# A change to a kernel

A Trainium2 kernel in raw Bass. Each change is traced through the code before it is run; then its result is given, and at the end why.

## The kernel

This version passes the check below. Parts that the changes do not touch are left out, as marked.

~~~python
import numpy as np
from contextlib import ExitStack
import concourse.bass as bass
from concourse import mybir
F32 = mybir.dt.float32
I32 = mybir.dt.int32
ALU = mybir.AluOpType
ACT = mybir.ActivationFunctionType
AX = mybir.AxisListType
P = 128
D = 128
H = 4
SUB = 4
TILE = P * SUB
# ... lines 15 to 20 stand in the diff
CH = P // H
HID = 256
HD = 64
# ... lines 24 to 31 left out
class Phase:
# ... lines 33 to 45 left out
    def sb(self, name, shape, dt=F32):
        return self.stack.enter_context(self.nc.sbuf_tensor(self.name + name, shape, dt))
    def ps(self, name, shape, dt=F32):
        return self.stack.enter_context(self.nc.psum_tensor(self.name + name, shape, dt))
    def sem(self, name):
        s = self.stack.enter_context(self.nc.semaphore(self.name + name))
        self.used.append(s)
        return s
    def sbs(self, name, shape, dt=F32, n=K):
        return [self.sb(f"{name}{k}", shape, dt) for k in range(n)]
    def sems(self, name, n=K):
        return [self.sem(f"{name}{k}") for k in range(n)]
# ... lines 58 to 61 left out
def edge_span(row, n, parts):
    return row[:, bass.ds(n * TILE, TILE)].to_broadcast([parts, TILE])
def broadcast_rows(sp, dst, src, done):
    sp.dma_start(dst, src.to_broadcast([P, dst.shape[1]])).then_inc(done, 16)
def wait_alone(eng, sem, value, own):
    eng.wait_ge(sem, value)
    eng.sem_inc(own, 1)
def gather(pool, out, table, index):
    return pool.indirect_dma_start(out=out, out_offset=None, in_=table,
                                   in_offset=bass.IndirectOffsetOnAxis(ap=index, axis=0))
# ... lines 72 to 79 left out
class Norm:
    def __init__(self, m, name, apart=False, ring=K):
# ... lines 82 to 85 left out
        self.stats_done, self.own, self.mv_done = (m.sem(f"{name}_{n}") for n in ("stats_done", "own", "mv_done"))
# ... lines 87 to 91 left out
    def moments(self, dve, k, done):
        dve.wait_ge(self.stats_done, done)
        dve.sem_inc(self.own, 1)
# ... lines 95 to 97 left out
    def root(self, act, k, done, eps):
# ... lines 99 to 103 left out
    def invert(self, dve, k, done):
# ... lines 105 to 118 left out
def past(eng, sem, value):
    if not isinstance(value, int) or value > 0:
        eng.wait_ge(sem, value)
# ... lines 122 to 167 left out
def gine_edges(nc, g):
    N, flat, F = g.NTE, g.EP // P, 2 * K
    fills = g.NP // (TILE * K)
    with Phase(nc, "gine_edges_") as m:
        idx = g.idx
# ... lines 173 to 176 left out
        hs, ea, rows = m.sbs("hs", [P, SUB, D], n=F), m.sbs("ea", [P, SUB, D], n=6), m.sbs("rows", [P, TILE])
        keep, sumT = m.sbs("keep", [P, TILE], n=4), m.sbs("sumT", [P, TILE], n=3)
        turned, msgT, back = ([m.ps(f"{n}{j}", [P, TILE]) for j in range(2)] for n in ("turned", "msgT", "back"))
        norm = Norm(m, "norm")
        src_in, dst_in, rows_in, steps, idx_made, keep_made, stored = (
            m.sem(n) for n in ("src_in", "dst_in", "rows_in", "steps", "idx_made", "keep_made", "stored"))
        ea_in, keep_in, own = m.sems("ea_in", 6), m.sems("keep_in", 4), m.sem("own")
# ... lines 184 to 187 left out
        h_made, turned_done, msgT_made, scanned, back_done, rows_made = (
            m.sem(n) for n in ("h_made", "turned_done", "msgT_made", "scanned", "back_done", "rows_made"))
        with nc.Block() as block:
# ... lines 191 to 212 left out
            def _(pool):
# ... lines 214 to 220 left out
                def place(n):
# ... lines 222 to 289 left out
            def _(act):
# ... lines 291 to 297 left out
                def relu(n):
# ... lines 299 to 306 left out
def gine_mlp(nc, g):
# ... lines 308 to 310 left out
    with Phase(nc, "gine_mlp_") as m:
# ... lines 312 to 317 left out
        turned, hid, y = ([m.ps(f"{n}{j}", [P, TILE]) for j in range(2)] for n in ("turned", "hid", "y"))
# ... lines 319 to 323 left out
        h_made, s_made, turned_done, sT_made, hid_done, hidT_made, y_done, yT_made, y_measured = (
            m.sem(n) for n in ("h_made", "s_made", "turned_done", "sT_made", "hid_done", "hidT_made", "y_done", "yT_made", "y_measured"))
        own, steps, y_root, mv_ready = m.sem("own"), m.sem("steps"), m.sem("y_root"), m.sem("mv_ready")
        with nc.Block() as block:
# ... lines 328 to 431 left out
            def _(act):
# ... lines 433 to 439 left out
                def copy_turned(k, i):
                    n = i * NB + k
                    act.wait_ge(turned_done, n + 1)
                    past(act, hid_done, n + 1 - RING)
                    act.activation(sT[k % RING][:, :], turned[k % 2][:, :], ACT.Copy).then_inc(sT_made, 1)
# ... lines 445 to 454 left out
def gine_finish(nc, g):
    nb = g.NTN // NB
    with Phase(nc, "gine_finish_") as m:
# ... lines 458 to 460 left out
        beta, beta_in, shifted_made, own = m.sb("beta", [P, SUB, D]), m.sem("beta_in"), m.sem("shifted_made"), m.sem("own")
        rows = [m.ps(f"rows{j}", [P, SUB, D]) for j in range(RING)]
        edge_row, edge_made = m.sb("edge_row", [P, g.NTE, 2, 16], I32), m.sem("edge_made")
        norm = Norm(m, "norm", apart=True)
        tile_in, out = m.sems("tile_in"), m.sems("out")
        cleared, ident_made, eps_set = (m.sem(n) for n in ("cleared", "ident_made", "eps_set"))
        bT_made, rows_done, x1_made, h1_made = (m.sem(n) for n in ("bT_made", "rows_done", "x1_made", "h1_made"))
        with nc.Block() as block:
# ... lines 469 to 487 left out
            def _(pool):
                make_identity(pool, ident, ident_made, cleared)
                pool.wait_ge(beta_in, 16 * SUB)
                def add_beta(k, i):
                    r, n = k % RING, i * NB + k
                    wait_alone(pool, x1_made, n + 1, own)
                    past(pool, out[r], 16 * turns(k, i))
                    pool.tensor_tensor(hx[r][:, :, 1, :], x1[r][:, :, :], beta[:, :, :], ALU.add).then_inc(shifted_made, 1)
                pool.iota(edge_row[:, :, :, :], pattern=[[TILE, g.NTE], [1, 2], [0, 16]], base=g.NP + 2, channel_multiplier=SUB).then_inc(edge_made, 1)
                for n in range(g.NTN):
                    add_beta(n % NB, n // NB)
                    if n == 0:
                        wait_alone(pool, edge_made, 1, own)
                    e, s = n // 2, n % 2
                    scatter_last(pool, g.POS[:, :], g.idx[:, e, 10 + s:11 + s], edge_row[:, e, s, :], g.NP - 1).then_inc(g.placed, 16)
                pool.wait_ge(g.placed, 32 * g.NTN)
# ... lines 504 to 532 left out
            def _(act):
                act.wait_ge(eps_set, 1)
                def batch_norm(k, i):
# ... lines 536 to 538 left out
                    act.activation(bT[r][:, :], yT[r][:, :], ACT.Identity, bias=g.bn_shift[:, :], scale=g.bn_scale[:, :]).then_inc(bT_made, 1)
# ... lines 540 to 548 left out
class Masks:
    def __init__(self, nc, name, stack, J):
        sb = lambda n, shape: stack.enter_context(nc.sbuf_tensor(f"{name}{n}", shape, F32))
# ... lines 552 to 555 left out
    def load(self, sp, g, done):
        for b, table in enumerate((g.KEEP, g.KEEPN)):
# ... lines 558 to 561 left out
    def make(self, dve, loaded, steps, lead_made, turned, row):
        dve.wait_ge(loaded, 8 * 16)
        for b in range(2):
            order = slice(None, None, -1) if b else slice(None)
            dve.tensor_tensor_scan(self.lead[b][:, order], self.keep[b][:, order], self.keep[b][:, order], 1.0, ALU.mult, ALU.mult).then_inc(lead_made, 1)
            dve.wait_ge(turned, b + 1)
            dve.tensor_copy(self.whole[:, b, :], row(b)).then_inc(steps, 1)
            dve.wait_ge(steps, b + 1)
            dve.tensor_scalar(self.wholecut[:, b, :], self.whole[:, b, :], -1.0, BIG, ALU.add, ALU.mult)
    def turn(self, pe, lead_made, ident, turned, row):
        for b in range(2):
            pe.wait_ge(lead_made, b + 1)
            pe.matmul(row(b), self.lead[b][:, self.end(b):self.end(b) + 1], ident[:, :], start=True, stop=True).then_inc(turned, 1)
def conv_logits(nc, g, layer):
    N = g.NTE
    spread = layer == 1
    tile = (lambda j: N - 1 - j) if spread else (lambda j: j)
    cols = lambda j: slice(tile(j) * TILE, (tile(j) + 1) * TILE)
    each, R, X, L, Q, S = 64 if spread else 128, 6 if spread else 5, 5, 3 if spread else 2, 2, 3
    node = lambda d: layer * N + d
    with Phase(nc, f"conv_logits{layer}_") as m:
        ident, att = m.sb("ident", [P, P]), m.sb("att", [D, H, 32])
        wl, wsum = m.sb("wl", [D, H * D]), m.sb("wsum", [D, H * D])
# ... lines 585 to 591 stand in the diff
        logit = [m.sbs(f"logit{j}_", [P, TILE], n=L) for j in range(2)]
        x2, h3, eps = m.sbs("x2", [P, SUB, D], n=X), m.sbs("h3", [P, SUB, D], n=Q), m.sb("eps", [P, 1])
        norm = Norm(m, "norm", ring=X)
        x2_in, x3_out, h3_out, h3_made, x3_made = m.sems("x2_in", X), m.sems("x3_out", X), m.sems("h3_out", Q), m.sem("h3_made"), m.sem("x3_made")
        hsT_ps, hdT_ps = m.ps("hsT_ps", [P, TILE]), m.ps("hdT_ps", [P, TILE])
# ... lines 597 to 602 stand in the diff
        mask_row = lambda b: dots[b][0:1, 0:P]
        masks_in, mask_steps, lead_made, lead_turned = (m.sem(n) for n in ("masks_in", "mask_steps", "lead_made", "lead_turned"))
        turned_done, hd_turned, hdT_made, diff_made, mean_step = (
            m.sem(n) for n in ("turned_done", "hd_turned", "hdT_made", "diff_made", "mean_step"))
        z_done, sloped_made = ([m.sem(f"{n}{j}") for j in range(2)] for n in ("z_done", "sloped_made"))
        leaky_made, dots_done, logit_made = ([m.sem(f"{n}{j}") for j in range(2)] for n in ("leaky_made", "dots_done", "logit_made"))
        with nc.Block() as block:
            @block.sync
            def _(sp):
# ... lines 612 to 615 left out
                sp.wait_ge(att_set, 1)
                with nc.allow_non_contiguous_dma("a column of each head"):
                    sp.dma_start(att[:, :, 0:1], att_in.rearrange("d (h o) -> d h o", o=1)).then_inc(weights_in, 16)
# ... lines 619 to 626 stand in the diff
                def store_logits(j):
                    for c in range(2):
                        sp.wait_ge(logit_made[c], j + 1)
# ... lines 630 to 638 left out
                sweep(N, [(0, load if spread else store_rows), (3, store_logits), (4, store_node), (0, load_x2)])
# ... lines 640 to 646 left out
                if not spread:
                    for r in range(R):
                        sp.wait_ge(hdx_out[r], 16 * len(range(r, N, R)))
            @block.gpsimd
            def _(pool):
                make_identity(pool, ident, ident_made, cleared)
                def add_mlp_row(d):
                    wait_alone(pool, h3_made, d + 1, own)
# ... lines 655 to 665 stand in the diff
                        else:
# ... lines 667 to 673 stand in the diff
                pe.wait_ge(weights_made, 1)
                g.masks.turn(pe, lead_made, ident, lead_turned, mask_row)
                def turn(j):
                    if spread:
                        pe.wait_ge(hd_in[j % 4], 16 * (j // 4 + 1))
                    else:
                        pe.wait_ge(rows_in[j % R], rows0[j % R] + each * (j // R + 1))
                    past(pe, diff_made, j)
                    for s in range(SUB):
                        last = pe.transpose(hdT_ps[:, s * P:(s + 1) * P], hd[j % 4][:, s, :] if spread else hdx[j % R][:, s, 0, :], ident[:, :])
                    if spread:
                        last.then_inc(hd_turned, 1)
                        pe.wait_ge(rows_in[j % R], rows0[j % R] + each * (j // R + 1))
                    for s in range(SUB):
                        last = pe.transpose(hsT_ps[:, s * P:(s + 1) * P], hs[j % R][:, s, :], ident[:, :])
                    last.then_inc(turned_done, 1)
                def z_self(j):
                    pe.wait_ge(hdT_made, j + 1)
                    for h in range(H):
                        past(pe, leaky_made[1], H * (j - 1) + h + 1)
                        pe.matmul(z[h][:, :], wsum[:, h * D:(h + 1) * D], hdT[j % 3][:, :],
# ... lines 695 to 714 left out
            def _(act):
                def copy_dst(j):
                    act.wait_ge(turned_done, j + 1)
                    past(act, z_done[0], H * (j - 2))
                    past(act, diff_made, j - 2)
                    act.activation(hdT[j % 3][:, :], hdT_ps[:, :], ACT.Copy).then_inc(hdT_made, 1)
                def slope(c):
                    def step(j):
                        for h in range(H):
# ... lines 724 to 726 left out
                            act.activation(sloped[(H * (2 * j + c) + h) % S][:, :], z[h][:, :], ACT.Copy, scale=SLOPE).then_inc(sloped_made[c], 1)
# ... lines 728 to 739 left out
                sweep(N, [(1, slope(0)), (2, normalize), (2, copy_dots(1))] + ([] if spread else [(0, copy_dst)]) +
                      [(0, lambda d: norm.root(act, d % X, d + 1, eps)), (1, slope(1)), (1, copy_dots(0))])
            @block.vector
            def _(dve):
                if spread:
                    dve.memset(hdT[2][:, 0:1], 0.0).then_inc(tail_set, 1)
# ... lines 746 to 762 left out
                dve.tensor_scalar(g.wmean[:, :], g.wmean[:, :], 1.0 / H, None, ALU.mult)
                g.masks.make(dve, masks_in, mask_steps, lead_made, lead_turned, mask_row)
# ... lines 765 to 776 stand in the diff
                    dve.wait_ge(hdT_made, j + 1)
                    dve.tensor_tensor(g.diffT[:, cols(j)], hsT_ps[:, :], hdT[j % 3][:, :],
                                      ALU.subtract).then_inc(diff_made, 1)
# ... lines 780 to 797 left out
                sweep(N, [(1, leak(0)), (0, node_moments)] + ([(0, spread_dst)] if spread else []) + [(0, diff), (1, leak(1))] +
                      [(1, lambda d: norm.scales(dve, d % X, d + 1))] + ([] if spread else [(2, add_mlp_row)]))
def edge_softmax(nc, g, layer, self_loops, share, spread=0):
    J = g.EP // CH
    with Phase(nc, f"edge_softmax{layer}_") as m:
# ... lines 803 to 808 left out
        loaded, cleared, ident_made, steps, turn_done, diff_done, exp_done, asked, alpha_made, alpha_out = (
            m.sem(n) for n in ("loaded", "cleared", "ident_made", "steps", "turn_done", "diff_done", "exp_done", "asked", "alpha_made", "alpha_out"))
# ... lines 811 to 813 left out
        with nc.Block() as block:
# ... lines 815 to 826 left out
            def _(dve):
                count, turned = [0], [0]
                def step(instruction):
                    count[0] += 1
                    instruction.then_inc(steps, 1)
                    dve.wait_ge(steps, count[0])
                def turn():
                    dve.sem_inc(asked, 1)
                    turned[0] += 1
                    dve.wait_ge(turn_done, turned[0])
# ... lines 837 to 892 left out
            def _(pe):
# ... lines 894 to 903 left out
                if spread:
# ... lines 905 to 910 left out
def conv_aggregate(nc, g, layer):
    N, final = g.NTE, layer == 1
    bias_in, gamma_in, beta_in = g.conv_norms[layer]
    flat = lambda t: t[:, :, :].rearrange("p a d -> p (a d)")
    with Phase(nc, f"conv_aggregate{layer}_") as m:
        ident, eps, nought, avg = m.sb("ident", [P, P]), m.sb("eps", [P, 1]), m.sb("nought", [P, 1]), m.sb("avg", [D, D])
        gamma, row, bias, centred = m.sb("gamma", [P, D]), m.sb("row", [P, TILE]), m.sb("bias", [D, 1]), m.sb("centred", [D, 1])
        keep, alpha, weighed = m.sbs("keep", [P, TILE], n=3), m.sbs("alpha", [P, H, TILE], n=3), m.sbs("weighed", [P, H, TILE], n=2)
        sumT, sumB, hdT = m.sbs("sumT", [P, TILE], n=2), m.sbs("sumB", [P, TILE], n=2), m.sbs("hdT", [P, TILE], n=2)
        hd, xd = m.sbs("hd", [P, SUB, D], n=3), m.sbs("xd", [P, SUB, D], n=3) if final else None
        base, scaled, res = m.sbs("base", [P, SUB, D], n=4), m.sbs("scaled", [P, SUB, D], n=2), m.sbs("res", [P, SUB, D], n=3)
# ... lines 922 to 928 stand in the diff
        norm = Norm(m, "norm", apart=True, ring=3) if final else None
        keep_in, alpha_in, hd_in, xd_in = m.sems("keep_in", 3), m.sems("alpha_in", 3), m.sems("hd_in", 3), m.sems("xd_in", 3)
        h_stored, x_stored, own = m.sems("h_stored", 2), m.sems("x_stored", 2), m.sem("own")
        cleared, ident_made, set_once, weights_in, mean_done, centred_made, pos_copied = (
            m.sem(n) for n in ("cleared", "ident_made", "set_once", "weights_in", "mean_done", "centred_made", "pos_copied"))
        weighed_made, part_done, scanned, sumB_made, hd_turned, hdT_made, o_done = (
            m.sem(n) for n in ("weighed_made", "part_done", "scanned", "sumB_made", "hd_turned", "hdT_made", "o_done"))
        squared, std_made, rstd_made, scaled_made, base_made, res_made, h_made, x_made, masked, inverted = (
            m.sem(n) for n in ("squared", "std_made", "rstd_made", "scaled_made", "base_made", "res_made", "h_made", "x_made", "masked", "inverted"))
        with nc.Block() as block:
            @block.sync
            def _(sp):
# ... lines 941 to 945 left out
                def load(n):
# ... lines 947 to 952 left out
                    sp.dma_start(hd[n % 3][:, :, :], node_rows(g.H2, g.NTN + n) if final else rows(0)).then_inc(hd_in[n % 3], 16)
# ... lines 954 to 956 left out
                    sp.dma_start(keep[n % 3][:, :], edge_span(g.KEEP, n, P)).then_inc(keep_in[n % 3], 16)
                def store(n):
                    sp.wait_ge(h_made, n + 1)
                    sp.dma_start(node_rows(g.H3 if final else g.H2, g.NTN + n), h_out[n % 2][:, :, :]).then_inc(h_stored[n % 2], 16)
# ... lines 961 to 969 left out
            def _(pool):
# ... lines 971 to 973 left out
                def await_weighed(n):
                    wait_alone(pool, weighed_made, H * (n + 1), own)
                def make_base(n):
                    past(pool, res_made, n - 3)
                    wait_alone(pool, hd_in[n % 3], 16 * (n // 3 + 1), own)
                    if final:
                        wait_alone(pool, xd_in[n % 3], 16 * (n // 3 + 1), own)
                    pool.tensor_tensor(flat(base[n % 4]), flat(hd[n % 3]), flat(xd[n % 3]) if final else row[:, :], ALU.add).then_inc(base_made, 1)
# ... lines 982 to 989 left out
                    pool.wait_ge(res_made, n + 1)
                    past(pool, x_stored[n % 2], 16 * (n // 2))
                    pool.tensor_tensor(flat(x_out[n % 2]), flat(res[n % 3]), row[:, :], ALU.add).then_inc(x_made, 1)
# ... lines 993 to 1003 stand in the diff
                pe.wait_ge(ident_made, 2)
                pe.wait_ge(weights_in, 16 * (2 + SUB))
                pe.matmul(hd_ps[0][:, 0:1], avg[:, :], bias[:, :], start=True, stop=True).then_inc(mean_done, 1)
# ... lines 1007 to 1013 left out
                def turn_dst(n):
                    pe.wait_ge(hd_in[n % 3], 16 * (n // 3 + 1))
                    past(pe, hdT_made, n + 1 - T)
                    for s in range(SUB):
                        last = pe.transpose(hd_ps[n % T][:, s * P:(s + 1) * P], hd[n % 3][:, s, :], ident[:, :])
                    last.then_inc(hd_turned, 1)
                def combine(n):
                    past(pe, scaled_made, n - 3)
                    pe.wait_ge(hdT_made, n + 1)
                    pe.wait_ge(sumB_made, n + 1)
                    for s in range(SUB):
                        pe.matmul(o[n % 4][:, s, :], sumB[n % 2][:, s * P:(s + 1) * P], ident[:, :], start=True, stop=False)
                        last = pe.matmul(o[n % 4][:, s, :], hdT[n % 2][:, s * P:(s + 1) * P], g.wmean[:, :], start=False, stop=True)
                    last.then_inc(o_done, 1)
                sweep(N, [(2, combine), (1, turn_dst), (0, project)])
            @block.scalar
            def _(act):
                act.wait_ge(set_once, 2)
                act.wait_ge(centred_made, 1)
                def copy_dst(n):
                    act.wait_ge(hd_turned, n + 1)
                    past(act, o_done, n - 1)
                    act.activation(hdT[n % 2][:, :], hd_ps[n % T][:, :], ACT.Copy).then_inc(hdT_made, 1)
# ... lines 1037 to 1040 left out
                def square(n):
                    act.wait_ge(o_done, n + 1)
# ... lines 1043 to 1046 left out
                def root(n):
                    act.wait_ge(squared, n + 1)
                    past(act, rstd_made, n - 1)
                    act.activation(std[n % 2][:, :], power[n % 2][:, :], ACT.Sqrt, bias=eps[:, :], scale=1.0 / D).then_inc(std_made, 1)
# ... lines 1051 to 1060 left out
                steps = [(2, square), (2, root), (1, copy_dst), (1, add_bias)]
# ... lines 1062 to 1067 left out
            def _(dve):
# ... lines 1069 to 1087 left out
                def scale(n):
# ... lines 1089 to 1111 left out
                sweep(N, [(3, scale), (0, weigh), (1, scan)] + ([(5, last_stats), (6, last_scales)] if final else []))
def conv_nodes(nc, g, layer, final):
    nb = g.NTN // NB
# ... lines 1115 to 1117 left out
    with Phase(nc, f"conv_nodes{layer}_") as m:
# ... lines 1119 to 1122 left out
        h = m.sbs("h", [P, SUB, D])
        x = m.sbs("x", [P, SUB, D]) if final else None
        hT = m.sbs("hT", [P, TILE], n=2)
        base, scaled = (m.sbs(n, [P, SUB, D]) for n in ("base", "scaled"))
# ... lines 1127 to 1137 stand in the diff
        cleared, ident_made, set_once, weights_in, bias_step, wmean_step = (
            m.sem(n) for n in ("cleared", "ident_made", "set_once", "weights_in", "bias_step", "wmean_step"))
        turned_done, hT_made, o_done, base_made = (m.sem(n) for n in ("turned_done", "hT_made", "o_done", "base_made"))
        squared, std_made, rstd_made = (m.sem(n) for n in ("squared", "std_made", "rstd_made"))
        scaled_made, sum_made, all_made = (m.sem(n) for n in ("scaled_made", "sum_made", "all_made"))
        own = m.sem("own")
# ... lines 1144 to 1146 left out
        with nc.Block() as block:
            @block.sync
            def _(sp):
# ... lines 1150 to 1160 left out
                def load(k, i):
                    r, n = k % RING, i * NB + k
                    rows = lambda c: g.HX[bass.ds(n * TILE, TILE), c, :].rearrange("(p a) d -> p a d", p=P)
                    sp.dma_start(h[r][:, :, :], node_rows(g.H2, n) if final else rows(0)).then_inc(tile_in[r], 16)
                    if final:
                        sp.dma_start(x[r][:, :, :], rows(1)).then_inc(tile_in[r], 16)
                def freed(k, i):
                    sp.wait_ge(base_made, i * NB + k + 1)
                    sp.wait_ge(o_done, i * NB + k + 1)
                def store(k, i):
                    r, n = k % RING, i * NB + k
                    sp.wait_ge(sum_made if final else all_made, n + 1)
                    sp.dma_start(node_rows(g.X2 if final else g.H2, n), res[r][:, :, :]).then_inc(out[r], 16)
# ... lines 1174 to 1177 left out
            def _(pool):
                make_identity(pool, ident, ident_made, cleared)
                pool.wait_ge(weights_in, 16 * n_weights)
                def make_base(k, i):
                    r, n = k % RING, i * NB + k
                    past(pool, sum_made, n + 1 - RING)
                    wait_alone(pool, tile_in[r], n_in * (turns(k, i) + 1), own)
# ... lines 1185 to 1197 stand in the diff
                pe.wait_ge(bias_step, 3)
                pe.wait_ge(wmean_step, 4)
                if final:
# ... lines 1201 to 1208 left out
                def turn(k, i):
                    r, n = k % RING, i * NB + k
                    pe.wait_ge(tile_in[r], n_in * (turns(k, i) + 1))
                    past(pe, hT_made, n - 1)
                    for a in range(SUB):
                        last = pe.transpose(turned[k % 2][:, a * P:(a + 1) * P], h[r][:, a, :], ident[:, :])
                    last.then_inc(turned_done, 1)
                def project(k, i):
# ... lines 1217 to 1223 left out
                    pe.wait_ge(hT_made, n + 1)
                    for a in range(SUB):
                        last = pe.matmul(o[:, a, :], hT[k % 2][:, a * P:(a + 1) * P], wmean[:, :],
                                         start=False, stop=True, skip_group_check=True)
                    last.then_inc(o_done, 1)
                sweep(g.NTN, [(lag, at(step)) for lag, step in [(0, turn), (1, project)]])
            @block.vector
            def _(dve):
# ... lines 1232 to 1246 left out
                if final:
                    dve.memset(square_ones[:, :], 1.0).then_inc(set_once, 1)
                    dve.wait_ge(set_once, 2)
                    for j in range(2):
# ... lines 1251 to 1261 stand in the diff
                def scale(k, i):
                    r, n = k % RING, i * NB + k
# ... lines 1264 to 1272 left out
                def finish(k, i):
                    r, n = k % RING, i * NB + k
# ... lines 1275 to 1281 stand in the diff
                act.wait_ge(set_once, 1)
                if final:
                    act.wait_ge(preloaded, 1)
                    act.activation(bias_rows[:, :], flat(o_ps[0]), ACT.Copy).then_inc(preloaded, 1)
                    act.wait_ge(preloaded, 2)
                def preload(k, i):
# ... lines 1288 to 1290 left out
                def copy_turned(k, i):
                    n = i * NB + k
                    act.wait_ge(turned_done, n + 1)
                    past(act, o_done, n - 1)
                    act.activation(hT[k % 2][:, :], turned[k % 2][:, :], ACT.Copy).then_inc(hT_made, 1)
                def square(k, i):
                    r, n = k % RING, i * NB + k
                    act.wait_ge(o_done, n + 1)
# ... lines 1299 to 1302 left out
                def root(k, i):
# ... lines 1304 to 1306 left out
                    act.activation(std[r][:, :], power[r][:, :], ACT.Sqrt, bias=eps[:, :], scale=1.0 / D).then_inc(std_made, 1)
                def relu(k, i):
                    r, n = k % RING, i * NB + k
# ... lines 1310 to 1316 stand in the diff
    flat = lambda t: t[:, :, :].rearrange("p a d -> p (a d)")
    with Phase(nc, "gat_logits_") as m:
        ident, eps = m.sb("ident", [P, P]), m.sb("eps", [P, 1])
        a_rows, product, wa = m.sb("a_rows", [P, 2, HID]), m.sb("product", [D, 2, HID]), m.sb("wa", [D, 2, H])
        hs, hd, hdT = m.sbs("hs", [P, SUB, D]), m.sbs("hd", [P, SUB, D], n=4), m.sbs("hdT", [P, TILE], n=2)
        logit, logit_dst = m.sbs("logit", [H, TILE], n=2), m.sbs("logit_dst", [H, TILE], n=2)
        x3, h4, total = m.sbs("x3", [P, SUB, D], n=8), m.sbs("h4", [P, SUB, D], n=4), m.sbs("total", [P, SUB, D], n=4)
        hsT_ps, hdT_ps = ([m.ps(f"{n}{j}", [P, TILE]) for j in range(2)] for n in ("hsT_ps", "hdT_ps"))
        e_ps, d_ps = [m.ps(f"e_ps{j}", [H, TILE]) for j in range(2)], m.ps("d_ps", [H, TILE])
        norm = Norm(m, "norm")
        rows_in, rows0 = g.gathered, g.begin(g.gathered, 64, N, 7)
        hd_in = m.sems("hd_in", 4)
        x_in, h4_out, total_out, logit_out, own = m.sems("x_in", 8), m.sems("h4_out", 4), m.sems("total_out", 4), m.sems("logit_out", 2), m.sem("own")
        cleared, ident_made, weights_in, product_made, weights_made, eps_set = (
            m.sem(n) for n in ("cleared", "ident_made", "weights_in", "product_made", "weights_made", "eps_set"))
        turned_done, hdT_made, hsT_made, e_done, d_done, logit_dst_made, logit_made = (
            m.sem(n) for n in ("turned_done", "hdT_made", "hsT_made", "e_done", "d_done", "logit_dst_made", "logit_made"))
# ... lines 1334 to 1336 left out
        with nc.Block() as block:
            @block.sync
            def _(sp):
# ... lines 1340 to 1346 left out
                def load_dst(n):
                    past(sp, turned_done, n - 3)
                    sp.dma_start(hd[n % 4][:, :, :], node_rows(g.H3, M + n)).then_inc(hd_in[n % 4], 16)
# ... lines 1350 to 1369 left out
            def _(pool):
                make_identity(pool, ident, ident_made, cleared)
                for n in range(N):
                    if n >= 7:
                        wait_alone(pool, turned_done, n - 6, own)
                    for s in range(SUB):
                        gather(pool, hs[n % 7][:, s, :], g.H3[:, :], g.idx[:, n, 12 + s:13 + s]).then_inc(rows_in[n % 7], 16)
            @block.tensor
            def _(pe):
# ... lines 1379 to 1381 left out
                def turn(n):
                    pe.wait_ge(rows_in[n % 7], rows0[n % 7] + 64 * (n // 7 + 1))
                    pe.wait_ge(hd_in[n % 4], 16 * (n // 4 + 1))
# ... lines 1385 to 1390 left out
                    last.then_inc(turned_done, 1)
                def score(n):
                    pe.wait_ge(hdT_made, n + 1)
# ... lines 1394 to 1396 left out
                    pe.matmul(d_ps[:, :], wa[:, 1, :], hdT[n % 2][:, :], start=True, stop=True).then_inc(d_done, 1)
# ... lines 1398 to 1402 left out
            def _(act):
                act.wait_ge(eps_set, 1)
                def copy_dst(n):
                    act.wait_ge(turned_done, n + 1)
                    past(act, d_done, n - 1)
                    act.activation(hdT[n % 2][:, :], hdT_ps[n % 2][:, :], ACT.Copy).then_inc(hdT_made, 1)
# ... lines 1409 to 1422 left out
            def _(dve):
# ... lines 1424 to 1431 left out
                def copy_src(n):
                    dve.wait_ge(turned_done, n + 1)
# ... lines 1434 to 1451 left out
def gat_aggregate(nc, g):
    N = g.NTE
    flat = lambda t: t[:, :, :].rearrange("p a d -> p (a d)")
    with Phase(nc, "gat_aggregate_") as m:
# ... lines 1456 to 1464 left out
        xd_in = m.sems("xd_in", 5)
        alpha_in, keep_in, weights_in = m.sems("alpha_in", 4), m.sems("keep_in", 4), m.sem("weights_in")
        h4_out, base_out = m.sems("h4_out", 4), m.sems("base_out", 3)
        cleared, ident_made, tail_set, eps_set = (m.sem(n) for n in ("cleared", "ident_made", "tail_set", "eps_set"))
        y_done, part_made, scanned, headsT_made, hid_done, hidT_made, o_done = (
            m.sem(n) for n in ("y_done", "part_made", "scanned", "headsT_made", "hid_done", "hidT_made", "o_done"))
        x3_made, h4_made, base_made = (m.sem(n) for n in ("x3_made", "h4_made", "base_made"))
        with nc.Block() as block:
# ... lines 1473 to 1545 left out
            def _(dve):
# ... lines 1547 to 1563 left out
                def add(n):
                    dve.wait_ge(o_done, n + 1)
# ... lines 1566 to 1578 left out
def mean_edges(nc, g):
    N = g.NTE
    table, col = g.H4, 12
    with Phase(nc, "mean_edges_") as m:
        F = 2 * K
        hs, sumT, rows = m.sbs("hs", [P, SUB, D], n=F), m.sbs("sumT", [P, TILE], n=3), m.sbs("rows", [P, SUB, D], n=7)
        keep, base = m.sbs("keep", [P, TILE], n=4), m.sbs("base", [P, SUB, D], n=6)
        two, counts, half = m.ps("two", [1, TILE]), m.sbs("counts", [1, TILE], n=2), m.sbs("half", [P, SUB], n=2)
        turned, back, counts_ps = ([m.ps(f"{n}{j}", [P, TILE]) for j in range(2)] for n in ("turned", "back", "counts_ps"))
        ident, cleared, ident_made = m.sb("ident", [P, P]), m.sem("cleared"), m.sem("ident_made")
        hs_in, hs0 = g.fetched, lambda n: 64 * len(range(n % F, N, F))
        placed, placed0 = g.scattered, g.start(g.scattered, 64 * N // 7)
        keep_in, base_in, set_once, own = m.sems("keep_in", 4), m.sems("base_in", 6), m.sem("set_once"), m.sem("own")
        turned_done, scanned, counted, half_made, back_done, rows_made = (
            m.sem(n) for n in ("turned_done", "scanned", "counted", "half_made", "back_done", "rows_made"))
        with nc.Block() as block:
            @block.sync
            def _(sp):
                def load(n):
                    past(sp, scanned, 2 * (n - 3))
                    sp.dma_start(keep[n % 4][:, :], edge_span(g.KEEP, n, P)).then_inc(keep_in[n % 4], 16)
# ... lines 1600 to 1603 left out
            def _(pool):
                make_identity(pool, ident, ident_made, cleared)
                def fetch(n):
                    if n >= F:
                        wait_alone(pool, turned_done, n - F + 1, own)
                    for s in range(SUB):
                        gather(pool, hs[n % F][:, s, :], table[:, :], g.idx[:, n, col + s:col + s + 1]).then_inc(hs_in[n % F], 16)
                def place(n):
                    wait_alone(pool, rows_made, n + 1, own)
                    for s in range(SUB):
                        scatter_last(pool, g.out[:, :], g.idx[:, n, 8 + s:9 + s], rows[n % 7][:, s, :], g.NP - 1).then_inc(placed[n % 7], 16)
                sweep(N, [(-9, fetch), (0, place)])
                for r in range(7):
                    pool.wait_ge(placed[r], placed0 + 64 * N // 7)
            @block.tensor
            def _(pe):
                pe.wait_ge(ident_made, 1)
                def turn(n):
# ... lines 1622 to 1625 left out
                    last.then_inc(turned_done, 1)
# ... lines 1627 to 1638 left out
            def _(dve):
# ... lines 1640 to 1643 left out
                def scan(n):
                    dve.wait_ge(keep_in[n % 4], 16 * (n // 4 + 1))
                    dve.wait_ge(turned_done, n + 1)
# ... lines 1647 to 1653 left out
                def finish(n):
# ... lines 1655 to 1659 left out
                    past(dve, placed[n % 7], placed0 + 64 * (n // 7) if n >= 7 else 0)
# ... lines 1661 to 1664 left out
                sweep(N, [(0, scan), (1, finish)])
class Graph:
    def start(self, sems, count):
        before = self.counted.get(id(sems), 0)
        self.counted[id(sems)] = before + count
        return before
    def begin(self, sems, each, tiles, ring):
        before = self.rings.get(id(sems), [0] * len(sems))
        self.rings[id(sems)] = [b + each * len(range(r, tiles, ring)) * (r < ring) for r, b in enumerate(before)]
        return before
def build(nc, g, phases=99):
    g.NTN, g.NTE = g.NP // TILE, g.EP // TILE
    dram = lambda name, shape, dt=F32: nc.dram_tensor(name, shape, dt).ap()
    g.AGG, g.HX, g.HDX = dram("AGG", (g.NP, D)), dram("HX", (g.NP, 2, D)), dram("HDX", (g.EP, 2, D))
    g.H2, g.H3, g.X2, g.X3, g.XE = (dram(n, (rows, D)) for n, rows in (
        ("H2", g.NP + g.EP), ("H3", g.NP + g.EP), ("X2", g.NP), ("X3", g.NP), ("XE", g.EP)))
    g.H4, g.BASE, g.POS = dram("H4", (g.NP + g.EP, D)), dram("BASE", (g.EP, D)), dram("POS", (g.NP, 16), I32)
    g.KEEP, g.KEEPN = dram("KEEP", (1, g.EP)), dram("KEEPN", (1, g.EP))
    g.YT = dram("YT", (g.NTN, P, TILE))
    g.LOGIT = [dram("LOGIT_SELF", (H, g.EP)), dram("LOGIT_EDGE", (H, g.EP))]
    g.ALPHA = dram("ALPHA", (H, g.EP))
# ... lines 1686 to 1695 stand in the diff
                 convolutions,
                 attention, mean_edges]
        for step in steps[:phases]:
            step(nc, g)
def attention(nc, g):
    with nc.sbuf_tensor("srcT", [D, g.EP], F32) as g.srcT, nc.sbuf_tensor("wn", [D, HID], F32) as g.wn:
# ... lines 1702 to 1706 left out
def convolutions(nc, g):
    with ExitStack() as kept:
        keep = lambda name, shape: kept.enter_context(nc.sbuf_tensor(name, shape, F32))
# ... lines 1710 to 1714 left out
def convolution(nc, g, layer):
    with ExitStack() as kept:
        keep = lambda name, shape: kept.enter_context(nc.sbuf_tensor(f"conv{layer}_{name}", shape, F32))
# ... lines 1718 to 1749 left out
    before, after = np.append(np.int32(-1), dst[:-1]), np.append(dst[1:], np.int32(-1))
# ... lines 1751 to 1760 left out
    g.N, g.NP, g.EP = sizes
# ... lines 1762 to 1781 left out
~~~

## The check

Each version is built for the chip and then run in the instruction-level simulator with its race detector on. The run must end, and the outputs must be finite and agree with the reference within bounds. A version can fail by a data race, a semaphore race, a deadlock, NaN or inf, wrong values, a read of memory that it has not written, or a refusal by the build. The simulator fills memory that was never written with NaN and refuses most reads of bytes that still belong to an earlier tile. The race detector takes semaphore waits and drains, with what follows from them, as order. Queue order serves between TensorE's matmuls and transposes, except in the row-tile case below; on another engine it does not order a compute instruction's write after an earlier compute instruction's read, whatever the distance. It also counts as data races, when nothing orders them, two engines on one PSUM bank and 32-partition quadrant, reads included; two matmuls from different row tiles of one tiling mode into one bank and quadrant; and two Pool instructions in which different Q7 cores both read or both write the same 16 partitions, the cores being counted from each operand's start partition. A wait on an engine's compute instruction covers its earlier compute instructions. Most reads of SBUF or PSUM bytes last written under another tensor's name are refused, padding included.

## Change 1, to the kernel above

~~~diff
--- before.py
+++ after.py
@@ -15,6 +15,8 @@
 K = 7
 RING = 7
 NB = 2 * RING
+EARLY = 15
+SEEN = EARLY + 1
 EPS = 1e-5
 SLOPE = 0.2
 BIG = 1e30
@@ -585,7 +587,7 @@
         mean = m.sb("mean", [D, H])
         hs, hdT = m.sbs("hs", [P, SUB, D], n=R), m.sbs("hdT", [P, TILE], n=3)
         if spread:
-            hd, keepn, hd_in, keepn_in = m.sbs("hd", [P, SUB, D], n=4), m.sbs("keepn", [P, TILE], n=4), m.sems("hd_in", 4), m.sems("keepn_in", 4)
+            hd, keepn, hd_in, keepn_in = m.sbs("hd", [P, SUB, D], n=4), m.sbs("keepn", [P, TILE], n=3), m.sems("hd_in", 4), m.sems("keepn_in", 3)
         else:
             hdx, hdx_out = m.sbs("hdx", [P, SUB, 2, D], n=R), m.sems("hdx_out", R)
         sloped, leaky = m.sbs("sloped", [P, TILE], n=S), m.sbs("leaky", [P, TILE], n=2 * H)
@@ -597,6 +599,8 @@
         z = [m.ps(f"z{h}", [P, TILE]) for h in range(H)]
         dots = [m.ps(f"dots{j}", [P, TILE]) for j in range(2)]
         rows_in, rows0, own = g.gathered, g.begin(g.gathered, each, N, R), m.sem("own")
+        if spread:
+            pos, seen, place_kept = m.sb("pos", [P, SEEN, SUB // 2, 16], I32), g.seen, m.sem("place_kept")
         logit_out = [m.sems(f"logit_out{j}_", L) for j in range(2)]
         cleared, ident_made, weights_in, att_set, weights_made, tail_set, eps_set = (
             m.sem(n) for n in ("cleared", "ident_made", "weights_in", "att_set", "weights_made", "tail_set", "eps_set"))
@@ -619,8 +623,8 @@
                 def load(j):
                     past(sp, hd_turned, j - 3)
                     sp.dma_start(hd[j % 4][:, :, :], node_rows(g.H2, g.NTN + tile(j))).then_inc(hd_in[j % 4], 16)
-                    past(sp, hdT_made, j - 3)
-                    sp.dma_start(keepn[j % 4][:, :], edge_span(g.KEEPN, tile(j), P)).then_inc(keepn_in[j % 4], 16)
+                    past(sp, hdT_made, j - 2)
+                    sp.dma_start(keepn[j % 3][:, :], edge_span(g.KEEPN, tile(j), P)).then_inc(keepn_in[j % 3], 16)
                 def store_rows(j):
                     sp.wait_ge(rows_in[j % R], rows0[j % R] + each * (j // R + 1))
                     sp.dma_start(g.HDX[j * TILE:(j + 1) * TILE, :, :].rearrange("(p a) t d -> p a t d", p=P), hdx[j % R][:, :, :, :]).then_inc(hdx_out[j % R], 16)
@@ -655,11 +659,22 @@
                     for a in range(SUB):
                         last = pool.tensor_tensor(x2[d % X][:, a, :], x2[d % X][:, a, :], g.mlp_row[:, :], ALU.add)
                     last.then_inc(x3_made, 1)
+                def look_up(j):
+                    for s in range(SUB // 2):
+                        gather(pool, pos[:, j % SEEN, s, :], g.POS[:, :], g.idx[:, tile(j), 2 + s:3 + s]).then_inc(seen[j % SEEN], 16)
+                def keep_place(j):
+                    wait_alone(pool, seen[j % SEEN], 32 * (j // SEEN + 1) - (32 if j % SEEN < EARLY else 0), own)
+                    pool.tensor_copy(g.idx[:, tile(j):tile(j) + 1, 14:16], pos[:, j % SEEN:j % SEEN + 1, :, 0]).then_inc(place_kept, 1)
                 def fetch(j):
                     if j >= R:
                         wait_alone(pool, turned_done, j - R + 1, own)
                         if not spread:
                             wait_alone(pool, hdx_out[j % R], 16 * (j // R), own)
+                    if spread:
+                        if j >= EARLY:
+                            wait_alone(pool, place_kept, j + 1 - EARLY, own)
+                        if j + EARLY < N:
+                            look_up(j + EARLY)
                     for s in range(SUB):
                         if spread:
                             gather(pool, hs[j % R][:, s, :], g.H2[:, :], g.idx[:, tile(j), 12 + s:13 + s]).then_inc(rows_in[j % R], 16)
@@ -667,7 +682,11 @@
                             gather(pool, hdx[j % R][:, s, :, :].rearrange("p t d -> p (t d)"), g.HX.rearrange("n t d -> n (t d)"),
                                    g.idx[:, j, 4 + s:5 + s]).then_inc(rows_in[j % R], 16)
                             gather(pool, hs[j % R][:, s, :], g.HX.rearrange("n t d -> (n t) d"), g.idx[:, j, 12 + s:13 + s]).then_inc(rows_in[j % R], 16)
+                    if spread and EARLY <= j + 1 < N:
+                        keep_place(j + 1)
                 sweep(N, [(1 - R, fetch)] + ([(2, add_mlp_row)] if spread else []))
+                if spread:
+                    wait_alone(pool, place_kept, N - EARLY, own)
             @block.tensor
             def _(pe):
                 pe.wait_ge(ident_made, 1)
@@ -765,12 +784,12 @@
                 if spread:
                     dve.wait_ge(tail_set, 1)
                 def spread_dst(j):
-                    dve.wait_ge(keepn_in[j % 4], 16 * (j // 4 + 1))
+                    dve.wait_ge(keepn_in[j % 3], 16 * (j // 3 + 1))
                     dve.wait_ge(hd_turned, j + 1)
                     past(dve, z_done[0], H * (j - 2))
                     past(dve, diff_made, j - 2)
                     past(dve, hdT_made, j)
-                    dve.tensor_tensor_scan(hdT[j % 3][:, ::-1], keepn[j % 4][:, ::-1], hdT_ps[:, ::-1], hdT[(j - 1) % 3][:, 0:1],
+                    dve.tensor_tensor_scan(hdT[j % 3][:, ::-1], keepn[j % 3][:, ::-1], hdT_ps[:, ::-1], hdT[(j - 1) % 3][:, 0:1],
                                            ALU.mult, ALU.add).then_inc(hdT_made, 1)
                 def diff(j):
                     dve.wait_ge(turned_done, j + 1)
@@ -922,7 +941,7 @@
         h_out, x_out = m.sbs("h_out", [P, SUB, D], n=2), m.sbs("x_out", [P, SUB, D], n=2) if final else None
         squares = m.sb("squares", [P, SUB, D])
         power, std, rstd = (m.sbs(n, [P, SUB], n=2) for n in ("power", "std", "rstd"))
-        pos = None if final else m.sb("pos", [P, N, SUB // 2, 16], I32)
+        pos = None if final else m.sb("pos", [P, N + EARLY, SUB // 2, 16], I32)
         T = 1 if final else 2
         part, hd_ps = ([m.ps(f"{n}{j}", [P, TILE]) for j in range(k)] for n, k in (("part", 2), ("hd_ps", T)))
         o = [m.ps(f"o{j}", [P, SUB, D]) for j in range(4)]
@@ -993,11 +1012,15 @@
                 def look_up(n):
                     for s in range(SUB // 2):
                         gather(pool, pos[:, n, s, :], g.POS[:, :], g.idx[:, n, s:s + 1]).then_inc(g.looked, 16)
+                    if n % 3 == 0 and n // 3 < EARLY:
+                        e = N - EARLY + n // 3
+                        for s in range(SUB // 2):
+                            gather(pool, pos[:, N + n // 3, s, :], g.POS[:, :], g.idx[:, e, 2 + s:3 + s]).then_inc(g.looked, 16)
                 sweep(N, [(0, await_weighed), (4, add_base), (0, make_base), (5, add_row) if final else (0, look_up)])
                 if not final:
-                    wait_alone(pool, g.looked, 16 * (g.NTN + 2 * N), own)
-                    pool.tensor_copy(g.idx[:, :, 12:14], pos[:, :, :, 0]).then_inc(pos_copied, 1)
-                    pool.tensor_copy(g.idx[:, :, 14:16], g.idx[:, :, 16:18]).then_inc(pos_copied, 1)
+                    wait_alone(pool, g.looked, 16 * 2 * (N + EARLY), own)
+                    pool.tensor_copy(g.idx[:, :, 12:14], pos[:, 0:N, :, 0]).then_inc(pos_copied, 1)
+                    pool.tensor_copy(g.idx[:, N - EARLY:N, 14:16], pos[:, N:N + EARLY, :, 0]).then_inc(pos_copied, 1)
                     pool.wait_ge(pos_copied, 2)
             @block.tensor
             def _(pe):
@@ -1127,11 +1150,9 @@
         res = scaled if final else m.sbs("res", [P, SUB, D])
         squares = m.sbs("squares", [P, SUB, D])
         power, std, rstd = (m.sbs(n, [P, SUB]) for n in ("power", "std", "rstd"))
-        pos = None if final else m.sb("pos", [P, g.NTE, 2, 16], I32)
         if final:
             square_ones, b1, relu_b1, w2 = m.sb("square_ones", [P, P]), m.sb("b1", [P, 2]), m.sb("relu_b1", [P, 2, P]), m.sb("w2", [P, 2, D])
         relu_made, c_done, row_made = (m.sem(n) for n in ("relu_made", "c_done", "row_made"))
-        pos_copied = m.sem("pos_copied")
         turned = [m.ps(f"turned{j}", [P, TILE]) for j in range(2)]
         o_ps = [m.ps(f"o_ps{j}", [P, SUB, D]) for j in range(4)]
         tile_in, out = m.sems("tile_in"), m.sems("out")
@@ -1185,13 +1206,6 @@
                     pool.tensor_tensor(flat(base[r]), flat(h[r]), flat(x[r]) if final else beta[:, :], ALU.add).then_inc(base_made, 1)
                 for n in range(g.NTN):
                     make_base(n % NB, n // NB)
-                    if not final:
-                        e, s = n // 2, n % 2
-                        gather(pool, pos[:, e, s, :], g.POS[:, :], g.idx[:, e, 2 + s:3 + s]).then_inc(g.looked, 16)
-                if not final:
-                    wait_alone(pool, g.looked, 16 * g.NTN, own)
-                    pool.tensor_copy(g.idx[:, :, 16:18], pos[:, :, :, 0]).then_inc(pos_copied, 1)
-                    pool.wait_ge(pos_copied, 1)
             @block.tensor
             def _(pe):
                 pe.wait_ge(ident_made, 1)
@@ -1251,11 +1265,6 @@
                         dve.tensor_scalar(relu_b1[:, j, :], square_ones[:, :], b1[:, j:j + 1], 0.0, ALU.mult, ALU.max).then_inc(relu_made, 1)
                     dve.wait_ge(c_done, 1)
                     dve.tensor_tensor(g.mlp_row[:, :], o_ps[3][:, 0, :], g.mlp_row[:, :], ALU.add).then_inc(row_made, 1)
-                def copy_turned(k, i):
-                    n = i * NB + k
-                    dve.wait_ge(turned_done, n + 1)
-                    past(dve, o_done, n - 1)
-                    dve.tensor_copy(hT[k % 2][:, :], turned[k % 2][:, :]).then_inc(hT_made, 1)
                 def invert(k, i):
                     dve.wait_ge(std_made, i * NB + k + 1)
                     dve.reciprocal(rstd[k % RING][:, :], std[k % RING][:, :]).then_inc(rstd_made, 1)
@@ -1275,7 +1284,7 @@
                     dve.wait_ge(base_made, n + 1)
                     dve.wait_ge(scaled_made, n + 1)
                     dve.tensor_tensor(flat(scaled[r]), flat(scaled[r]), flat(base[r]), ALU.add).then_inc(sum_made, 1)
-                steps = ([] if final else [(0, copy_turned)]) + [(2, invert), (2, scale), (3, finish)]
+                steps = [(2, invert), (2, scale), (3, finish)]
                 sweep(g.NTN, [(lag, at(step)) for lag, step in steps])
             @block.scalar
             def _(act):
@@ -1310,7 +1319,7 @@
                     act.wait_ge(sum_made, n + 1)
                     past(act, out[r], 16 * turns(k, i))
                     act.activation(res[r][:, :, :], scaled[r][:, :, :], ACT.Relu).then_inc(all_made, 1)
-                steps = ([(0, preload), (0, copy_turned)] if final else []) + [(1, square), (1, root)] + ([] if final else [(4, relu)])
+                steps = ([(0, preload)] if final else []) + [(0, copy_turned), (1, square), (1, root)] + ([] if final else [(4, relu)])
                 sweep(g.NTN, [(lag, at(step)) for lag, step in steps])
 def gat_logits(nc, g):
     N, M = g.NTE, g.NTN
@@ -1686,10 +1695,10 @@
     with ExitStack() as kept:
         sems = lambda name, n: [kept.enter_context(nc.semaphore(f"{name}{k}")) for k in range(n)]
         g.gathered, g.scattered, g.fetched = sems("gathered", K), sems("scattered", K), sems("fetched", 2 * K)
-        g.placed, g.looked = sems("placed", 1)[0], sems("looked", 1)[0]
+        g.placed, g.looked, g.seen = sems("placed", 1)[0], sems("looked", 1)[0], sems("seen", SEEN)
         g.counted, g.rings = {}, {}
         keep = lambda name, shape: kept.enter_context(nc.sbuf_tensor(name, shape, F32))
-        g.idx = kept.enter_context(nc.sbuf_tensor("idx", [P, g.NTE, 18], I32))
+        g.idx = kept.enter_context(nc.sbuf_tensor("idx", [P, g.NTE, 16], I32))
         g.last = kept.enter_context(nc.sbuf_tensor("last", [P, g.NTE, SUB], F32))
         g.bn_scale, g.bn_shift = keep("bn_scale", [D, 1]), keep("bn_shift", [D, 1])
         steps = [gine_edges, gine_mlp, gine_finish,
~~~

### Trace

1. Hunks in order.
   - Constants `EARLY = 15` and `SEEN = 16`.
   - `conv_logits`, layer 1: `keepn` and `keepn_in` go from 4 slots to 3. A new `pos` [P,16,2,16] I32, `g.seen` and `place_kept` appear.
   - Sync `load`: the wait becomes `hdT_made, j - 2`, slot `j % 3`.
   - Pool: `look_up`, `keep_place`, additions in `fetch`, and a closing wait.
   - Vector `spread_dst`: `j % 3`.
   - `conv_aggregate`, layer 0: `pos` grows to N+15 rows, with extra gathers on `g.looked`, a new wait total and a new second copy.
   - `conv_nodes`: `pos`, `pos_copied`, the gathers and the copy into 16:18 go; `copy_turned` moves from Vector to Scalar for the non-final layer.
   - `build`: 16 `seen` semaphores; `idx` narrows from 18 columns to 16.

2. The size N matters. `e, s = n // 2, n % 2` over NTN tiles gives NTN = 2N, and `placed0 + 64 * N // 7` wants N to be a multiple of 7. The sizes themselves are left out.
   In layer 1 `conv_logits` the large printed buffers are: ident, att, wl and wsum 5120; hs 12288; hdT 6144; hd 8192; keepn 6144; sloped 6144; leaky 16384; logit 12288; x2 10240; h3 4096; pos 2048. These make 89088 bytes.
   `diffT` spans EP columns, 2048·N bytes. With N=49 that is 100352; with N=56 it is 114688, which with masks of four J-wide rows passes about 208 KiB. So N is probably 49 or less, and the tightness of the buffers suggests 49.

3. Does space still suffice? In layer 1 `conv_logits`, `keepn` gives back 2048 and `pos` takes 16·2·16·4 = 2048, so the change is zero; `idx` shrinks by 8·N.
   In layer 0 `conv_aggregate`, `pos` adds 15·128 = 1920 bytes, less 392 from `idx` at N=49. Its printed buffers make: ident, avg, gamma 1536; row 2048; keep 6144; alpha 24576; weighed 16384; sumT, sumB, hdT 12288; hd 6144; base 8192; scaled 4096; res 6144; h_out 4096; squares 2048; pos 8192. That is 101888.
   With diffT 100352, idx 3136 and last 784 these make 206160, below the limit. Whether the masks (about 14 KB) are still held there is left out. If they were held at N=49, the version before would also have been over, and it passes. So they are not held, or N is smaller. The room left is plausible.

4. Does the total for `g.looked` match? Increments per trip: 2×16 for columns 0 and 1; and when `n % 3 == 0 and n // 3 < EARLY`, 2×16 more. Trips n = 0, 3, …, 42 give 15 extras if N ≥ 43. The wait is `16 * 2 * (N + EARLY)`, at N=49 2048 = 49·32 + 15·32.
   `conv_nodes` no longer contributes, and the term NTN has gone from the wait. With N=42, n would stop at 39, giving only 14 extras, and the wait would hang. The unseen size decides this; step 2 favours 49.

5. Are the early rows placed right? Row N+n//3 holds tile `e = N - EARLY + n // 3`, with columns 2+s, through `g.POS`, as the removed gather did. The copy `idx[:, N - EARLY:N, 14:16]` from `pos[:, N:N + EARLY, :, 0]` matches index for index, with shape [P,15,2].
   Both copies follow the `looked` wait, write disjoint bytes, and start at partition 0, so each Q7 core stays on its own partitions. `pool.wait_ge(pos_copied, 2)` closes the phase.

6. Are columns 14:16 ready in layer 1? `tile(j) = N-1-j`, so j = 0..14 are tiles N-1..N-15, the early ones.
   At fetch(0), `look_up(15)` uses slot 15 and seen[15]. At fetch(1), look_up(16) uses slot 0. At fetch(14), after its row gathers, `EARLY <= j + 1` calls keep_place(15): the wait is 32·(0+1) − 0 = 32, right. It raises `place_kept` to 1. fetch(15) waits for 15+1−15 = 1 and then gathers with tile(15).
   keep_place(16): 32·2 − 32 = 32, the first use of slot 0. keep_place(31): slot 15, 64. keep_place(32): slot 0, 64. The counts are exact.

7. Slot reuse: look_up(31) goes out in fetch(16), after the wait for `place_kept` 2, which covers keep_place(15), the last reader of slot 15. In general look_up(j+15) reuses slot (j−1)%16, read by keep_place(j−1), and fetch(j) has waited through keep_place(j).
   Could two lookups share one semaphore in flight? Look_up(j+16) goes out after keep_place(j) has waited for full completion of look_up(j), so no partial counts mix. The Trainium skill's DMA page warns of exactly such shared counts in flight; here each slot has its own.

8. Last trips, N=49: look_up runs while j+15 < 49, so to j=33 (tile index 48). keep_place goes to 48 at fetch(47). Calls 15..48 are 34 = N − EARLY, the closing wait. Then `gat_logits` and `mean_edges` read columns 12..15 with every tile filled.
   Operands: `idx[:, t:t+1, 14:16]` and `pos[:, s:s+1, :, 0]` are both [P,1,2], I32, SBUF, legal on Pool. No gather in flight reads bytes of tile(j) that keep_place(j) writes, since fetch(j) is later.

9. `keepn` with three slots: load(3) overwrites slot 0, read by scan 0, and waits hdT_made ≥ 1. load(10) waits 8, which is scan 7, slot 1. The order is right; `keepn_in` 16·(j//3+1) matches.
   Can this tighter wait deadlock? load(j) waits on scan(j−3), whose printed needs are hd(j−3), keepn(j−3), z of j−6, diff of j−6 and the scan before it. Sync has done trip j−1, so stores through logits j−4 and nodes j−5 are issued. From other engines, fetch(j) itself waits only for `turned_done` j−R+1. No cycle appears among the printed waits.

10. Can Pool's new waits stall it? keep_place(j+1) waits on gathers issued 14 fetches before, which depend on nothing later. `place_kept` is Pool's own and already behind it. `add_mlp_row` keeps its place in the sweep.

11. `copy_turned` on Scalar: `turned_done, n + 1`, `o_done, n - 1`, writes `hT[k % 2]`, increments `hT_made`. PE turn(n) waits `hT_made, n - 1`, so `turned` banks are ordered between PE and Scalar. Scalar trip t does copy(t), then square(t−1) with `o_done` t; PE does turn(t), project(t−1), where project waits `hT_made` t, already made in trip t−1. relu(t−4) follows Vector finish(t−4). There is no cycle. Vector drops the function from its list, so no name dangles; the lines of project left out are not judged.

12. Other effects: nothing printed still uses columns 16:18 after the copy was replaced; the fill of `idx` is left out. Semaphores: 30 shared become 46, beside those of each phase, against the 256 on the core, of which some are reserved. `g.seen` is used by layer 1 only, starting at zero. `POS` was fully scattered before `pool.wait_ge(g.placed, 32 * g.NTN)`.

13. No fault follows from the printed lines. The riskiest new access is fetch(j)'s gather through columns 14:16 written by `keep_place`; `wait_alone(pool, place_kept, j + 1 - EARLY, own)` closes it. The remaining doubts are N below 43 (a hang on `looked`) and space in layer 0 aggregation; both depend on unseen sizes. The forecast is a pass.

Verdict before the run: it passes the check (chance of passing: 83 in 100).

### Result

The version passed the check. It also gave the right result on a Trainium2 chip.

## Why change 1 passed

A near version failed with a data race:

~~~text
RaceCondition: Single-core race (core 0)
WRITE(conv_logits1_pos) without proper synchronization with prior op READ(conv_logits1_pos) that updates gathered3 to 1456, but this WRITE only waited on gathered3 >= 1408. The current op is SDMA packets on SWDGE queue 0 (qPoolDynamic) engines 0,1,2,3,4,5,6,7,8,9,10,11,12,13,14,15 (#1204 on engine 0).
[cut]
~~~

From that version to this one:

~~~diff
--- before.py
+++ after.py
@@ -664,4 +664,5 @@
                         gather(pool, pos[:, j % SEEN, s, :], g.POS[:, :], g.idx[:, tile(j), 2 + s:3 + s]).then_inc(seen[j % SEEN], 16)
                 def keep_place(j):
+                    wait_alone(pool, seen[j % SEEN], 32 * (j // SEEN + 1) - (32 if j % SEEN < EARLY else 0), own)
                     pool.tensor_copy(g.idx[:, tile(j):tile(j) + 1, 14:16], pos[:, j % SEEN:j % SEEN + 1, :, 0]).then_inc(place_kept, 1)
                 def fetch(j):
@@ -670,22 +671,21 @@
                         if not spread:
                             wait_alone(pool, hdx_out[j % R], 16 * (j // R), own)
-                    late = spread and j >= EARLY
-                    if spread and j + EARLY < N:
-                        look_up(j + EARLY)
-                    if late:
-                        wait_alone(pool, seen[j % SEEN], 32 * (j // SEEN + 1) - (32 if j % SEEN < EARLY else 0), own)
+                    if spread:
+                        if j >= EARLY:
+                            wait_alone(pool, place_kept, j + 1 - EARLY, own)
+                        if j + EARLY < N:
+                            look_up(j + EARLY)
                     for s in range(SUB):
                         if spread:
-                            place = pos[:, j % SEEN, s - SUB // 2, 0:1] if late and s >= SUB // 2 else g.idx[:, tile(j), 12 + s:13 + s]
-                            gather(pool, hs[j % R][:, s, :], g.H2[:, :], place).then_inc(rows_in[j % R], 16)
+                            gather(pool, hs[j % R][:, s, :], g.H2[:, :], g.idx[:, tile(j), 12 + s:13 + s]).then_inc(rows_in[j % R], 16)
                         else:
                             gather(pool, hdx[j % R][:, s, :, :].rearrange("p t d -> p (t d)"), g.HX.rearrange("n t d -> n (t d)"),
                                    g.idx[:, j, 4 + s:5 + s]).then_inc(rows_in[j % R], 16)
                             gather(pool, hs[j % R][:, s, :], g.HX.rearrange("n t d -> (n t) d"), g.idx[:, j, 12 + s:13 + s]).then_inc(rows_in[j % R], 16)
-                    if late:
-                        keep_place(j)
+                    if spread and EARLY <= j + 1 < N:
+                        keep_place(j + 1)
                 sweep(N, [(1 - R, fetch)] + ([(2, add_mlp_row)] if spread else []))
                 if spread:
-                    pool.wait_ge(place_kept, N - EARLY)
+                    wait_alone(pool, place_kept, N - EARLY, own)
             @block.tensor
             def _(pe):
~~~

The weak place is the reuse of a `pos` slot in layer 1 `conv_logits`. `look_up(j + EARLY)` writes slot (j−1)%16. In this version only `keep_place(j-1)`, a Pool copy, reads that slot, and fetch(j) first runs `wait_alone(pool, place_kept, j + 1 - EARLY, own)`, which covers keep_place(j). The row gathers read their index from `g.idx`, so no DMA reads `pos`.

In the near version the late gathers took `pos[:, j % SEEN, s - SUB // 2, 0:1]` as index, and nothing waited for them before the slot was written again. The message names a WRITE of `conv_logits1_pos` against a READ that takes `gathered3` to 1456, with only 1408 awaited. The gap is 48, three gathers of 16, so the READ is the s = 2 gather, the first that used `pos`. If layer 0 left 1280 there (ten tiles of 128), this is likely fetch(15), against look_up(31) in fetch(16): both use slot 15, and `turned_done` 11 covers turn(10) and earlier, of which the last on `gathered3` is turn(9), hence 1408.

The rule comes from the message and the Trainium skill's DMA page: here one queue does not order the gather's index read before the later DMA's write of that index, and a wait for the gather's full completion count would.

The trace in hindsight. The forecast was right. Step 7 decided it: look_up(31) in fetch(16) waits for `place_kept` 2, which covers keep_place(15). Step 6's counts (32, 32, 64, 64) and step 8's 34 calls recount correctly for N = 49.

Step 8 is false in "to j=33 (tile index 48)": the argument is 48, and tile(48) is 0 at N = 49. The finding stands.

Step 13 names the gather through columns 14:16 as the riskiest access; the near run shows the rewrite of `pos` as the other side closed by the same line.

Steps 2 to 4 rested on a guessed N, and step 3 also on whether the masks are held. The pass settles that space suffices and that N is at least 43, since the `looked` total was met.

To carry over. When an indirect DMA takes its index from a reused buffer, check that its completion is awaited before the slot is written again; a wait on an older trip does not cover it. Copying the index out by a compute instruction whose semaphore the rewriter awaits removes that reader.
